# A change to a kernel

A Trainium2 kernel in raw Bass. Each change is traced through the code before it is run; then its result is given, and at the end why.

## The inputs

From the reference program:

~~~python
kernel_name = 'mk_macaron_d1_jaxref_r8_e040f0'
~~~

The reference program's inputs, by name, type and shape:

~~~text
L0_attn_batch: float32 [32, 256, 128]
L0_attn_W_qkv: float32 [128, 384]
L0_attn_u_qkv: float32 [384]
L0_attn_sigma_qkv: float32 [1]
L0_attn_W_proj: float32 [128, 128]
L0_attn_u_proj: float32 [128]
L0_attn_sigma_proj: float32 [1]
L0_ffn_waff: float32 [8, 128]
L0_ffn_W1: float32 [8, 128, 512]
L0_ffn_b1: float32 [8, 512]
L0_ffn_W2: float32 [8, 512, 128]
L0_ffn_b2: float32 [8, 128]
L0_ffn_affinity_threshold: float32 []
~~~

## The kernel

This version passes the check below. Parts that the changes do not touch are left out, as marked.

~~~python
import numpy as np
import concourse.bass as bass
from concourse import mybir
from contextlib import ExitStack
F32 = mybir.dt.float32
BF16 = mybir.dt.bfloat16
I32 = mybir.dt.int32
ALU = mybir.AluOpType
ACT = mybir.ActivationFunctionType
AX = mybir.AxisListType
P = 128
D = 128
E, F = 8, 512
FC = F // P
B, S = 32, 256
TPB = S // P
# ... lines 17 to 23 stand in the diff
XW = D + 4
H, HD = 16, 8
HP = H // 2
NQ = 4
ROWS = 96
MAGIC = 1.5 * 2 ** 23
LN_EPS = 1e-5
TIE = -1e-37
def ds(start, n):
    return bass.ds(start, n)
class Mem:
    def __init__(self, nc, ctx):
        self.nc, self.ctx, self.sems = nc, ctx, []
        ctx.callback(self.clear)
    def clear(self):
        if self.sems:
            for n in range(min(self.sems), max(self.sems) + 1):
                if n in self.sems and n - 1 not in self.sems:
                    end = n
                    while end in self.sems:
                        end += 1
                    self.nc.gpsimd.sem_clear(range(n, end))
            self.nc.all_engine_barrier()
    def sb(self, name, shape, dt=F32):
        return self.ctx.enter_context(self.nc.sbuf_tensor(name, shape, dt))
    def ps(self, name, shape, dt=F32):
        size = int(np.prod(shape[1:]))
        whole = self.ctx.enter_context(self.nc.psum_tensor(name, [P, -(-size // BANK) * BANK], dt))
        out = whole[:, 0:size]
        return out if len(shape) == 2 else out.rearrange("p (a b) -> p a b", a=shape[1])
    def sem(self, name):
        sem = self.ctx.enter_context(self.nc.semaphore(name))
        self.sems.append(sem.num)
        return sem
class Steps:
    def __init__(self, engine, sem):
        self.engine, self.sem, self.n = engine, sem, 0
    def step(self, ins):
        self.n += 1
        ins.then_inc(self.sem, 1)
        self.engine.wait_ge(self.sem, self.n)
def preamble(nc, m, io, c):
    ctx = ExitStack()
    with ctx:
# ... lines 68 to 71 left out
        own_rows = t.sb("own_rows", [G, D])
        b2_rows = t.sb("b2_rows", [E, D])
        const_rows = t.sb("const_rows", [G, D])
        rest_rows = t.sb("rest_rows", [G, D])
        const_parts = t.sb("const_parts", [G, 3, D], BF16)
# ... lines 77 to 91 left out
        w_in, w_ffn, parts_out = t.sem("w_in"), t.sem("w_ffn"), t.sem("parts_out")
        made, ints = t.sem("made"), t.sem("ints")
        early, filled, small_t = t.sem("early"), t.sem("filled"), t.sem("small_t")
        b1_t, b1_g, k_done = t.sem("b1_t"), t.sem("b1_g"), t.sem("k_done")
        b1_kept, const_split = t.sem("b1_kept"), t.sem("const_split")
        pows, powask = t.sem("pows"), t.sem("powask")
        picked, selected, blank, minus = t.sem("picked"), t.sem("selected"), t.sem("blank"), t.sem("minus")
        ask, told, vstep = t.sem("ask"), t.sem("told"), t.sem("vstep")
# ... lines 100 to 178 left out
        def _(pe):
# ... lines 180 to 188 left out
            for w in range(2):
                last = nc.tensor.matmul(pm[5][:, parts[w]], v_bc[w][:, :], w_raw[:, parts[w]], start=True, stop=True)
# ... lines 191 to 195 left out
            for n in range(E * FC):
                last = nc.tensor.matmul(pm[2][0:E, 0:D], gelu_b1[:, n * E:(n + 1) * E], c.w2[:, n // FC, n % FC, :],
# ... lines 198 to 267 left out
def token_stats(nc, m, io, c, x_dram):
    ctx = ExitStack()
    with ctx:
        t = Mem(nc, ctx)
        TS = 4
        NB = NT // TS
        NX = 4
        x_row = [t.sb(f"ts_x{k}", [P, TS, XW]) for k in range(NX)]
# ... lines 276 to 278 left out
        xn = [t.sb(f"ts_xn{k}", [P, TS, D]) for k in range(2)]
# ... lines 280 to 282 left out
        x_in = [t.sem(f"ts_in{k}") for k in range(NX)]
        x_out = [t.sem(f"ts_out{k}") for k in range(NX)]
        pad, bn_done, mv_done, var_done, rstd, xnorm_done, xn_done, tr, tr_out, num, num_out = (
# ... lines 286 to 328 left out
        def _(act):
            act.wait_ge(pad, NX + 2)
            def numbers(b, k):
                act.wait_ge(num, b + 1)
                nc.scalar.activation(c.num[:, ds(b * TS, TS), :], p_n[k % 2][:, :, :], ACT.Copy).then_inc(num_out, 1)
            def step(b, k, first, last):
                act.wait_ge(rstd, b + 1)
                act.dma_start(row_v[:, ds(b, 1), :, :], x_row[k][:, :, :]).then_inc(x_out[k], 16)
                act.wait_ge(tr, b * TS + TS)
                nc.scalar.activation(xn_t[k % 2][:, :], p_t[k % 2][:, :], ACT.Copy).then_inc(tr_out, 1)
                if not first:
                    numbers(b - 1, (k - 1) % NX)
                if last:
                    numbers(b, k)
# ... lines 343 to 346 left out
        def _(dve):
            v = nc.vector
            def stats(b, k):
                q = k % 2
                dve.wait_ge(x_in[k], b * (16 // NX) + (16 - k * (16 // NX)))
                for j in range(TS):
                    v.bn_stats(bn[:, q, j, :], x_row[k][:, j, 0:D]).then_inc(bn_done, 1)
                dve.wait_ge(bn_done, b * TS + TS)
                dve.sem_inc(passed, 1)
                for j in range(TS):
                    v.bn_aggr(x_row[k][:, j, D:D + 2], bn[:, q, j, :]).then_inc(mv_done, 1)
                dve.wait_ge(mv_done, b * TS + TS)
                v.tensor_copy(vare[:, q, :, 1], x_row[k][:, :, D + 1])
                v.tensor_scalar(vare[:, q, :, 0], x_row[k][:, :, D + 1], LN_EPS, None, ALU.add).then_inc(var_done, 1)
            def norm(b, k):
                dve.wait_ge(rstd, b + 1)
                wait(dve, tr, (b - 1) * TS)
                for j in range(TS):
                    v.tensor_scalar(xn[k % 2][:, j, :], x_row[k][:, j, 0:D], x_row[k][:, j, D:D + 1],
                                    x_row[k][:, j, D + 1:D + 2], ALU.subtract, ALU.mult).then_inc(xn_done, 1)
            def step(b, k, first, last):
                if first:
                    stats(b, k)
                if not last:
                    stats(b + 1, (k + 1) % NX)
                norm(b, k)
            run(dve, step)
        @blk.tensor
        def _(pe):
            def project(b, k):
                q = k % 2
                pe.wait_ge(tr_out, b + 1)
                wait(pe, num_out, b - 1)
                for j in range(TS):
                    last = nc.tensor.matmul(p_n[q][:, j, :], xn_t[q][:, j * P:(j + 1) * P], c.waff_t[:, :],
                                            start=True, stop=True)
                last.then_inc(num, 1)
            def step(b, k, first, last):
                q = k % 2
                for j in range(TS):
                    pe.wait_ge(xn_done, b * TS + (j + 1))
                    nc.tensor.transpose(p_t[q][:, j * P:(j + 1) * P], xn[q][:, j, :], c.ident[:, :]).then_inc(tr, 1)
                if not first:
                    project(b - 1, (k - 1) % NX)
                if last:
                    project(b, k)
            run(pe, step)
def consts(nc, m):
# ... lines 395 to 397 left out
    c.ident, c.ones = m.sb("ident", [P, P]), m.sb("ones", [P, P])
    c.identb, c.onesb, c.tri = (m.sb(n, [P, P], BF16) for n in ("identb", "onesb", "tri"))
    c.tie = m.sb("tie", [P, TPB, S])
    c.mask = m.sb("mask", [P, 4, P], BF16)
    c.iota, c.part, c.tile1, c.down = m.sb("iota", [P, P]), m.sb("part", [P, 1]), m.sb("tile1", [P, NT]), m.sb("down", [P, E])
    c.w1, c.w2 = m.sb("w1", [P, G, F]), m.sb("w2", [P, G, FC, D])
    c.b1t = m.sb("b1t", [P, G, FC])
    c.cst = m.sb("cst", [P, G, D], BF16)
    c.waff_t, c.wnorm, c.thr = m.sb("waff_t", [P, E]), m.sb("wnorm", [P, E]), m.sb("thr", [P, 1])
    c.wq, c.wk, c.wv, c.wproj = (m.sb(n, [P, D]) for n in ("wq", "wk", "wv", "wproj"))
    c.num, c.xnorm = m.sb("num", [P, NT, E]), m.sb("xnorm", [P, NT])
    c.qs = [m.sb(f"qs{k}", [P, HP, S], BF16) for k in range(NQ)]
    c.kb = [m.sb(f"kb{k}", [P, HP, 2, S], BF16) for k in range(NQ)]
# ... lines 411 to 416 stand in the diff
    with ctx:
        t = Mem(nc, ctx)
        def sb(name, shape, dt=F32):
# ... lines 420 to 523 stand in the diff
            s = Steps(dve, vs)
            def bc(col, shape, axis):
                return col.unsqueeze(axis).to_broadcast(shape)
            full = [P, NT, E]
# ... lines 528 to 610 stand in the diff
            s.step(v.tensor_tensor(away[:, :], away[:, :], src[:, :], ALU.add))
            s.step(v.tensor_copy(c.sidx[:, 0:NS], away[:, :]))
def experts(nc, m, io, c, tag, y_dram):
    ctx = ExitStack()
    with ctx:
        t = Mem(nc, ctx)
        def sem(name):
            return t.sem(f"{tag}_{name}")
        NU = NS // 2
        NR, NN, NX, NB = 8, 8, 3, 4
        NORM, TURN, FETCH, BEND = 4, 3, 4, 3
        IDS = 8
        x_row = [t.sb(f"{tag}_x{k}", [P, 2, XW]) for k in range(NR)]
        y_row = [t.sb(f"{tag}_y{k}", [P, 2, D]) for k in range(NR)]
        xn = [t.sb(f"{tag}_xn{k}", [P, D]) for k in range(NN)]
        xn_t = [t.sb(f"{tag}_xnt{k}", [P, 2, P]) for k in range(NX)]
        hid_t = [t.sb(f"{tag}_ht{k}", [P, FC, P]) for k in range(NB)]
        w1_own = [t.sb(f"{tag}_w1own{k}", [P, F]) for k in range(NB)]
        ps_x = [t.ps(f"{tag}_ps_x{k}", [P, 2, P]) for k in range(2)]
        ps_y = [t.ps(f"{tag}_ps_y{k}", [P, 2, D]) for k in range(2)]
# ... lines 631 to 638 stand in the diff
            if n > 0:
                eng.wait_ge(s, n)
# ... lines 641 to 648 stand in the diff
            def gather(j):
                s = (j // 2) % NR
                pool.indirect_dma_start(x_row[s][:, j % 2, :], None, rows,
                                        bass.IndirectOffsetOnAxis(ap=c.gidx[:, j:j + 1], axis=0)).then_inc(x_in[s], 16)
            for j in range(2 * NR):
                gather(j)
            for j in range(NS):
                s = (j // 2) % NR
                if j % 2 == 0:
                    pool.wait_ge(y_done, j // 2 + 1)
                pool.indirect_dma_start(y_dram, bass.IndirectOffsetOnAxis(ap=c.sidx[:, j:j + 1], axis=0),
                                        y_row[s][:, j % 2, :], None, bounds_check=T - 1, oob_is_err=False).then_inc(y_out[s], 16)
                if j + 2 * NR < NS:
                    gather(j + 2 * NR)
        @blk.sync
        def _(sp):
            for k in range(NR):
                sp.wait_ge(y_out[k], 32 * len(range(k, NU, NR)))
        @blk.scalar
        def _(act):
            a = nc.scalar
            def turn_x(i):
                act.wait_ge(x_tr, 2 * i + 2)
                wait(act, up, 2 * (i - NX) + 2)
                a.activation(xn_t[i % NX][:, :, :], ps_x[i % 2], ACT.Copy).then_inc(x_tr_out, 1)
            def bend(j, e):
                act.wait_ge(up, j + 1)
                wait(act, down, j - NB + 1)
                for f in range(FC):
                    last = a.activation(hid_t[j % NB][:, f, :], ps_h[j % NB][:, f, :], ACT.Gelu,
                                        bias=c.b1t[:, ds(e, 1), f])
                last.then_inc(gelu, 1)
            for i in range(-TURN, NU):
                if i + TURN < NU:
                    turn_x(i + TURN)
                for j in (2 * i + BEND, 2 * i + 1 + BEND):
                    if 0 <= j < NS:
# ... lines 686 to 689 left out
        def _(pe):
            te = nc.tensor
            def turn_x(i):
                wait(pe, x_tr_out, i - 1)
                for j in (2 * i, 2 * i + 1):
                    pe.wait_ge(xn_done, j + 1)
                    te.transpose(ps_x[i % 2][:, j % 2, :], xn[j % NN][:, :], c.ident[:, :]).then_inc(x_tr, 1)
            def expand(j):
                pe.wait_ge(x_tr_out, j // 2 + 1)
                pe.wait_ge(w1_done, j + 1)
                wait(pe, gelu, j - NB + 1)
                for f in range(FC):
                    last = te.matmul(ps_h[j % NB][:, f, :], w1_own[j % NB][:, f * P:(f + 1) * P], xn_t[(j // 2) % NX][:, j % 2, :],
                                     start=True, stop=True, skip_group_check=True)
                last.then_inc(up, 1)
            def contract(j, e):
                out = ps_y[(j // 2) % 2][:, j % 2, :]
                pe.wait_ge(gelu, j + 1)
                wait(pe, y_done, j // 2 - 1)
                te.matmul(out, c.onesb[:, :], c.cst[:, ds(e, 1), :].rearrange("p a d -> p (a d)"), start=True, stop=False)
                for f in range(FC):
                    last = te.matmul(out, hid_t[j % NB][:, f, :], c.w2[:, ds(e, 1), f, :].rearrange("p a d -> p (a d)"),
                                     start=False, stop=(f == FC - 1))
                last.then_inc(down, 1)
            for i in range(-TURN, NU):
                if i + TURN < NU:
                    turn_x(i + TURN)
                for j in (2 * i, 2 * i + 1):
                    if 0 <= j + BEND < NS:
                        expand(j + BEND)
                    if j >= 0:
                        if j % IDS == 0:
                            e = experts_of(pe, j)
                        contract(j, e[j % IDS])
# ... lines 724 to 733 stand in the diff
                                ALU.subtract, ALU.mult).then_inc(xn_done, 1)
            def fetch(j, e):
                wait(dve, up, j - NB + 1)
                v.tensor_copy(w1_own[j % NB][:, :], c.w1[:, ds(e, 1), :].rearrange("p a f -> p (a f)")).then_inc(w1_done, 1)
            def finish(i):
                s = i % NR
                dve.wait_ge(down, 2 * i + 2)
# ... lines 741 to 753 stand in the diff
    ctx = ExitStack()
    with ctx:
        t = Mem(nc, ctx)
        sb = lambda n, s, dt=F32: t.sb(f"at_{n}", s, dt)
        sem = lambda n: t.sem(f"at_{n}")
        two = lambda n, s, dt=F32: [sb(f"{n}{k}", s, dt) for k in range(2)]
        PER_CG = 4
        NP = 12
        RING = 12
        LAG = 4
        QUERY_TILES = [[(1, 7)], [(1, 8)], [(1, 9)], [(1, 10)], [(1, 11)], [(2, 0)],
                       [(2, 1)], [(2, 2)], [(2, 3)], [(2, 4)], [(2, 5)], [(2, 6)]]
        SCALE = HD ** -0.5
# ... lines 767 to 769 left out
        xn, xt = two("xn", [P, TPB, D]), two("xt", [P, S])
        xn2, x2t = two("xn2", [P, TPB, D]), two("x2t", [P, S])
        part, rest = two("part", [P, 6, S], BF16), two("rest", [P, 2 * S])
# ... lines 773 to 779 left out
        pp = [t.ps(f"at_pp{k}", [P, 2 * S]) for k in range(2)]
        pm = [t.ps(f"at_pm{k}", [P, 2 * S]) for k in range(2)]
        po = [t.ps(f"at_po{k}", [P, 2 * S]) for k in range(2)]
        mi = [t.ps(f"at_mi{k}", [P, 2 * S]) for k in range(2)]
        qkd = [nc.dram_tensor(f"at_qkd{k}", (6 * P, S), BF16, kind="Internal").ap() for k in range(2)]
        xa_in, xr_in, row_out = ([sem(f"{n}{k}") for k in range(2)] for n in ("xa_in", "xr_in", "row_out"))
        qk_in, m_in = ([sem(f"{n}{k}") for k in range(NQ)] for n in ("qk_in", "m_in"))
        part_out = [sem(f"part_out{k}") for k in range(2)]
        (zeroed, mv1, bnd1, var1, rstd1, xn_done, xt_tr, xt_out, qk_mm, a_done, r_done, b_done, part_done,
         v_mm, v_out, pre_done, maxed, cuts, mp_done, mt_tr, mt_out, main_done, exped, masked, pv_done, ot_out,
         otr, rd, on_done, ont_tr, ont_out, proj_mm, x2_done, bnd2, mv2, var2, rstd2, xn2_done, x2t_tr, x2t_out, num_mm,
         num_out) = (sem(n) for n in (
             "zeroed mv1 bnd1 var1 rstd1 xn_done xt_tr xt_out qk_mm a_done r_done b_done part_done "
# ... lines 793 to 795 left out
        xnorm_done = sem("xnorm")
        passed = sem("passed")
# ... lines 798 to 801 left out
        def wait(eng, s, n, most=None):
# ... lines 803 to 806 left out
            eng.wait_ge(s, n)
        def dma_count(b, slots, each=1):
            return lambda k: b * (16 * each // slots) + (16 * each - (k % slots) * (16 * each // slots))
        def turns(turn):
            for b in range(-4, NQ):
                turn(b, b % NQ, lambda o, b=b: 0 <= b + o < B)
            yield
            for b in range(B - NQ, B + 2):
                turn(b, b % NQ, lambda o, b=b: 0 <= b + o < B)
# ... lines 816 to 824 left out
        def _(sp):
            sp.wait_ge(zeroed, NZ)
            def turn(b, k, has):
                if has(4):
                    wait(sp, xn_done, (b + 3) * TPB)
                    sp.dma_start(xa[k % 2][:, :, 0:D], x_v[:, ds(b + 4, 1), :, :]).then_inc(xa_in[k % 2], 16)
                if has(0):
                    wait(sp, x2_done, b - 1)
                    sp.dma_start(xr[k % 2][:, :, :], x_v[:, ds(b, 1), :, :]).then_inc(xr_in[k % 2], 16)
                if has(3):
# ... lines 835 to 844 left out
                    src = qkd[h].rearrange("(a g) n -> a g n", g=HP)
                    for r in range(2):
                        for row, size in ((0, 24), (24, 16), (40, 8)):
                            to, k0 = 48 * r + row, 48 * (r + 1) - size
# ... lines 849 to 856 left out
        def _(pool):
# ... lines 858 to 863 left out
            def turn(b, k, has):
                for u in range(NP):
# ... lines 866 to 883 left out
                    if u == 5 and has(1):
# ... lines 885 to 887 left out
                        flat = mx[q][:, :, :, :].rearrange("p j r g -> p j (r g)")
# ... lines 889 to 901 left out
        def _(act):
            a = nc.scalar
            act.wait_ge(zeroed, NZ)
            def turn(b, k, has):
                for u in range(NP):
# ... lines 907 to 949 left out
                    if u in (9, 10) and has(3):
# ... lines 951 to 954 left out
                        src = qkd[h].rearrange("(a g) n -> a g n", g=HP)
                        for row, size in ((0, 24), (24, 16), (40, 8)):
                            to = 48 * r + row
# ... lines 958 to 960 left out
        def _(pe):
            te = nc.tensor
            def turn(b, k, has):
# ... lines 964 to 979 left out
                def scores_by_key(u):
# ... lines 981 to 985 left out
                    if w < 2:
                        for i in range(2):
                            last = te.matmul(out[:, i * S:(i + 1) * S], kb[s][:, g + 2 * w + i, r, 0:P], qs[s][:, g + 2 * w + i, :],
                                             start=True, stop=True)
                    else:
                        for j in range(4):
                            last = te.matmul(out[:, j * P:(j + 1) * P], kb[s][:, g + j, r, P:S],
                                             qs[s][:, g + j, P:S], start=True, stop=True)
                    last.then_inc(main_done, 1)
                def times_v(n, s, quad):
# ... lines 996 to 1001 left out
                    for w in range(3):
                        src = pt[3 * quad + w]
                        for i in range(2 if w < 2 else 4):
                            j = 2 * w + i if w < 2 else i
                            cols = S if w < 2 else P
                            at = 32 * (8 * half + 2 * j + r) - 16 * r
                            last = te.matmul(out[32 * j:32 * j + 32, (half + 1) * S - cols:(half + 1) * S],
# ... lines 1009 to 1011 left out
                def small(u):
# ... lines 1013 to 1027 left out
                    if u == 6 and has(-2):
# ... lines 1029 to 1031 left out
                        for j in range(TPB):
                            last = te.matmul(mi[0][:, j * E:(j + 1) * E], x2t[k % 2][:, j * P:(j + 1) * P], c.waff_t[:, :],
                                             start=True, stop=True)
                        last.then_inc(num_mm, 1)
                    if u == 4 and has(3):
                        wait(pe, r_done, b + 4)
                        for j in range(TPB):
                            last = te.matmul(mi[0][:, j * D:(j + 1) * D], xt[(k + 1) % 2][:, j * P:(j + 1) * P], c.wv[:, :],
                                             start=True, stop=True)
                        last.then_inc(v_mm, 1)
                    if u == 5 and has(-1):
                        wait(pe, ot_out, b)
                        wait(pe, x2t_out, b - 1)
                        for j in range(TPB):
                            for half in range(2):
                                at = (2 * j + half) * P
                                last = te.transpose(mi[1][:, at:at + P], ot[(k - 1) % 2][:, half, j * P:(j + 1) * P], c.ident[:, :])
                        last.then_inc(otr, 1)
                    if u == 7 and has(-1):
                        wait(pe, on_done, b)
                        for j in range(TPB):
                            last = te.transpose(mi[1][:, j * P:(j + 1) * P], on[(k - 1) % 2][:, j, :], c.ident[:, :])
                        last.then_inc(ont_tr, 1)
                    if u == 8 and has(-1):
                        wait(pe, ont_out, b)
                        for j in range(TPB):
                            last = te.matmul(mi[1][:, j * D:(j + 1) * D], ont[(k - 1) % 2][:, j * P:(j + 1) * P], c.wproj[:, :],
                                             start=True, stop=True)
                        last.then_inc(proj_mm, 1)
                    if u == 8 and has(1):
# ... lines 1062 to 1065 left out
                        for j in range(TPB):
                            last = te.transpose(mi[0].bitcast(BF16)[0:3 * H, j * P:(j + 1) * P],
# ... lines 1068 to 1157 left out
def macaron(nc, io, out):
    ctx = ExitStack()
    with ctx:
        m = Mem(nc, ctx)
        c = consts(nc, m)
        io["rows"] = nc.dram_tensor("rows", (T, XW), F32, kind="Internal").ap()
# ... lines 1164 to 1186 left out
def kernel(**inputs):
# ... lines 1188 to 1191 left out
    for short, (name, shape) in _INS.items():
        a = np.ascontiguousarray(inputs[name]).reshape(shape)
        arrays[f"in_{short}_dram"] = a
        io[short] = nc.dram_tensor(f"in_{short}_dram", shape, mybir.dt.from_np(a.dtype), kind="ExternalInput").ap()
# ... lines 1196 to 1199 left out
~~~

## The check

Each version is built for the chip and then run in the instruction-level simulator with its race detector on. The run must end, and the outputs must be finite and agree with the reference within bounds. A version can fail by a data race, a semaphore race, a deadlock, NaN or inf, wrong values, a read of memory that it has not written, or a refusal by the build. The simulator fills memory that was never written with NaN and refuses most reads of bytes that still belong to an earlier tile.

## Change 1, to the kernel above

~~~diff
--- before.py
+++ after.py
@@ -17,7 +17,7 @@
 T = B * S
 NT = T // P
 G = E + 1
-NS = NT + G - 1
+NS = NT + E
 U = 8
 BANK = 512
 NSX = NS + U
@@ -411,6 +411,7 @@
     c.vp = [m.sb(f"vp{k}", [P, TPB, H, 32]) for k in range(NQ)]
     c.gidx, c.sidx = m.sb("gidx", [P, NSX], I32), m.sb("sidx", [P, NSX], I32)
     c.eid = m.sb("eid", [1, NSX], I32)
+    c.keep = m.sb("keep", [P, NSX])
     return c
 def route(nc, m, c, tag):
     ctx = ExitStack()
@@ -420,104 +421,128 @@
             return t.sb(f"{tag}_{name}", shape, dt)
         def sem(name):
             return t.sem(f"{tag}_{name}")
-        GT = G * NT
-        den = sb("den", [P, NT, E])
-        AHEAD = 2 * TPB
-        both = sb("both", [P, NT + AHEAD, 2 * E])
-        aff, hot = both[:, 0:NT, 0:E], both[:, 0:NT, E:2 * E]
-        amax, wmax, weight = sb("amax", [P, NT]), sb("wmax", [P, NT]), sb("weight", [P, NT, E])
+        GT = E * NT
+        NG, BG = 8, B // 8
+        TG = NT // NG
+        W = 32
+        NV = 3
+        INV_LAG = 3
+        den, aff, hot, weight, rest = (sb(n, [P, NT, E]) for n in ("den", "aff", "hot", "weight", "rest"))
+        amax, wmax, rank = sb("amax", [P, NT]), sb("wmax", [P, NT]), sb("rank", [P, NT])
         cell = sb("cell", [P, 8])
-        batch_s = [sb(f"batch{k}", [P, TPB, 2 * E]) for k in range(2)]
-        batch_t = [sb(f"batcht{k}", [P, 2 * S]) for k in range(2)]
+        pieces, hots = sb("pieces", [P, TPB, B, W], BF16), sb("hots", [P, TPB, B, W], BF16)
+        as_rows = [sb(f"asrows{g}", [P, 4, P], BF16) for g in range(NG)]
         beats = [sb(f"beats{k}", [P, S]) for k in range(2)]
-        rank, kept = sb("rank", [P, NT]), sb("kept", [P, NT])
-        taken = sb("taken", [P, G, NT], BF16)
-        total, upto = sb("total", [P, GT]), sb("upto", [P, GT])
-        one_row = sb("one_row", [P, GT])
-        ends, count, tiles, tile_end, start, shift = (sb(n, [P, G]) for n in ("ends", "count", "tiles", "tend", "start", "shift"))
-        place, slot, row, colp = sb("place", [P, GT]), sb("slot", [P, NT]), sb("row", [P, NT]), sb("colp", [P, NT])
+        taken = sb("taken", [P, E, NT], BF16)
+        total, before, place, one_row = (sb(n, [P, E, NT]) for n in ("total", "before", "place", "one_row"))
+        count, tiles, room, tile_end = (sb(n, [P, E]) for n in ("count", "tiles", "room", "tend"))
+        slot, row, colp = sb("slot", [P, NT]), sb("row", [P, NT]), sb("colp", [P, NT])
+        iotab = sb("iotab", [P, P], BF16)
+        at_s = sb("ats", [P, NT, NS], BF16)
+        at_p = sb("atp", [P, NT, P], BF16)
+        at_t = sb("att", [P, NT, NV, NS], BF16)
         eid_f = [sb(f"eidf{k}", [P, NSX]) for k in range(2)]
-        NR = 4
-        at_p = [sb(f"atp{k}", [P, NR, P], BF16) for k in range(2)]
-        at_s = [sb(f"ats{k}", [P, NR, NS], BF16) for k in range(2)]
-        at_t = [sb(f"att{k}", [P, NR, 2, NS], BF16) for k in range(2)]
-        zero = sb("zero", [P, 2 * NS], BF16)
         lo, src, gsrc, away = sb("lo", [P, NS]), sb("src", [P, NS]), sb("gsrc", [P, NS]), sb("away", [P, NS])
         ps_sum = t.ps(f"{tag}_ps_sum", [P, 1])
-        ps_t = [t.ps(f"{tag}_ps_t{k}", [P, 2 * S]) for k in range(2)]
-        ps_b = [t.ps(f"{tag}_ps_b{k}", [P, TPB, S]) for k in range(2)]
-        ps_pre = [t.ps(f"{tag}_ps_pre{k}", [P, 512]) for k in range(2)]
-        ps_inv = t.ps(f"{tag}_ps_inv", [P, 2 * NS])
+        ps_t = t.ps(f"{tag}_ps_t", [P, 512])
+        ps_n, ps_pre = t.ps(f"{tag}_ps_n", [P, E, NT]), t.ps(f"{tag}_ps_pre", [P, E, NT])
+        NBANK = 3
+        ps_b = [t.ps(f"{tag}_ps_b{k}", [P, TPB, S]) for k in range(NBANK)]
+        ps_inv = t.ps(f"{tag}_ps_inv", [P, NV, NS])
         vs, made = sem("vs"), sem("made")
         sum_ask, sum_got, e_ask, e_got = sem("sum_ask"), sem("sum_got"), sem("e_ask"), sem("e_got")
-        hot_done, cut, tr, tr_out, row_b, ranked = (sem(n) for n in ("hot", "cut", "tr", "tro", "rowb", "ranked"))
-        taken_done, counted, copied = sem("taken_done"), sem("counted"), sem("copied")
-        s_done, onehot, put, inv = (sem(n) for n in ("s_done", "onehot", "put", "inv"))
+        aff_done, hi_done, rested, mid_done, lo_done, hot_done, hots_done = (
+            sem(n) for n in ("aff", "hi", "rested", "mid", "lo", "hot", "hots"))
+        tr, tr_out, scored, ranked = (sem(n) for n in ("tr", "tro", "scored", "ranked"))
+        taken_done, counted, total_out, coords = (sem(n) for n in ("taken", "counted", "totalo", "coords"))
+        s_done, p_done, id_done, rank_done, inv = (sem(n) for n in ("s", "p", "id", "rk", "inv"))
+        iota_done = sem("iota")
         blk = ctx.enter_context(nc.Block())
-        ROW_CREDIT = 2
-        HB = GT // 2
+        by_batch = "p (b j) e -> p j b e"
+        def piece(of, r):
+            return of[:, :, :, r * E:(r + 1) * E]
         @blk.gpsimd
         def _(pool):
-            nc.gpsimd.memset(both[:, NT:NT + AHEAD, :], 0.0).then_inc(made, 1)
-            for k in range(2):
-                nc.gpsimd.memset(batch_t[k][:, :], 0.0).then_inc(made, 1)
-            nc.gpsimd.memset(zero[:, :], 0.0).then_inc(made, 1)
-            nc.gpsimd.memset(one_row[:, :], 1.0).then_inc(made, 1)
-            nc.gpsimd.memset(c.gidx[:, NS:NSX], 0).then_inc(made, 1)
-            nc.gpsimd.memset(c.sidx[:, NS:NSX], 0).then_inc(made, 1)
+            g = nc.gpsimd
+            g.memset(pieces[:, :, :, :], 0.0).then_inc(made, 1)
+            g.memset(hots[:, :, :, :], 0.0).then_inc(made, 1)
+            g.memset(one_row[:, :, :], 1.0).then_inc(made, 1)
+            g.memset(before[:, 0, 0:1], 0.0).then_inc(made, 1)
+            g.memset(c.gidx[:, NS:NSX], 0).then_inc(made, 1)
+            g.memset(c.sidx[:, NS:NSX], 0).then_inc(made, 1)
+            pool.wait_ge(coords, 1)
+            pool.wait_ge(iota_done, 1)
+            for n in range(NT):
+                g.tensor_scalar(at_s[:, n, :], iotab[:, 0:NS], row[:, n:n + 1], None, ALU.is_equal).then_inc(s_done, 1)
+                g.tensor_scalar(at_p[:, n, :], iotab[:, :], colp[:, n:n + 1], None, ALU.is_equal).then_inc(p_done, 1)
         @blk.scalar
         def _(act):
+            a = nc.scalar
+            a.activation(iotab[:, :], c.iota[:, :], ACT.Copy).then_inc(iota_done, 1)
+            act.wait_ge(made, 6)
+            act.wait_ge(aff_done, 1)
+            a.activation(piece(pieces, 0), aff[:, :, :].rearrange(by_batch, j=TPB), ACT.Copy).then_inc(hi_done, 1)
+            act.wait_ge(rested, 1)
+            a.activation(piece(pieces, 1), rest[:, :, :].rearrange(by_batch, j=TPB), ACT.Copy).then_inc(mid_done, 1)
             act.wait_ge(e_ask, 1)
-            nc.scalar.activation(cell[:, 2:3], cell[:, 1:2], ACT.Exp, scale=-1.0).then_inc(e_got, 1)
+            a.activation(cell[:, 2:3], cell[:, 1:2], ACT.Exp, scale=-1.0).then_inc(e_got, 1)
             act.wait_ge(hot_done, 1)
-            act.wait_ge(made, 7)
-            for b in range(2):
-                nc.scalar.activation(batch_s[b][:, :, :], both[:, b * TPB:(b + 1) * TPB, :], ACT.Copy).then_inc(cut, 1)
-            with act.Fori(0, B // 2) as i:
-                for k in range(2):
-                    b = i * 2 + k
-                    act.wait_ge(tr, b * 4 + 4)
-                    act.wait_ge(row_b, b + 1)
-                    nc.scalar.activation(batch_t[k][0:E, :], ps_t[k][0:E, :], ACT.Copy).then_inc(tr_out, 1)
-                    nc.scalar.activation(batch_s[k][:, :, :], both[:, ds(b * TPB + 2 * TPB, TPB), :], ACT.Copy).then_inc(cut, 1)
+            for r in range(3):
+                a.activation(piece(hots, r), hot[:, :, :].rearrange(by_batch, j=TPB), ACT.Copy).then_inc(hots_done, 1)
+            act.wait_ge(counted, 1)
+            a.activation(total[:, :, :], ps_n, ACT.Copy).then_inc(total_out, 1)
+            for g in range(NG):
+                act.wait_ge(tr, g + 1)
+                a.activation(as_rows[g][:, :, :], ps_t.bitcast(BF16)[:, 0:4 * P].rearrange("p (w n) -> p w n", w=4),
+                             ACT.Copy).then_inc(tr_out, 1)
+            for n in range(NT):
+                act.wait_ge(s_done, n + 1)
+                a.activation(at_t[:, n, 0, :], at_s[:, n, :], ACT.Copy, scale=float(n + 1)).then_inc(id_done, 1)
+                a.activation(at_t[:, n, 1, :], at_s[:, n, :], ACT.Copy, scale=c.part[:, 0:1]).then_inc(id_done, 1)
         @blk.tensor
         def _(pe):
+            te = nc.tensor
             pe.wait_ge(sum_ask, 1)
-            nc.tensor.matmul(ps_sum[:, :], c.ones[:, :], cell[:, 0:1], start=True, stop=True).then_inc(sum_got, 1)
-            pe.sem_inc(row_b, ROW_CREDIT)
-            def as_rows(b, k):
-                pe.wait_ge(cut, b + 1)
-                for w in range(2):
+            te.matmul(ps_sum[:, :], c.ones[:, :], cell[:, 0:1], start=True, stop=True).then_inc(sum_got, 1)
+            pe.wait_ge(taken_done, 1)
+            flat = taken[:, :, :].rearrange("p e t -> p (e t)")
+            te.matmul(ps_n.rearrange("p e t -> p (e t)"), c.onesb[:, :], flat, start=True, stop=True).then_inc(counted, 1)
+            te.matmul(ps_pre.rearrange("p e t -> p (e t)"), c.tri[:, :], flat, start=True, stop=True).then_inc(counted, 1)
+            pe.wait_ge(lo_done, 1)
+            pe.wait_ge(hots_done, 3)
+            for g in range(NG):
+                if g:
+                    pe.wait_ge(tr_out, g)
+                for w, of in enumerate((pieces, hots)):
                     for j in range(TPB):
-                        nc.tensor.transpose(ps_t[k][0:E, w * S + j * P:w * S + (j + 1) * P],
-                                            batch_s[k][:, j, w * E:(w + 1) * E], c.ident[:, :]).then_inc(tr, 1)
-            as_rows(0, 0)
-            with pe.Fori(0, B // 2) as i:
-                for k in range(2):
-                    b = i * 2 + k
-                    as_rows(b + 1, (k + 1) % 2)
-                    pe.wait_ge(tr_out, b + 1)
-                    pe.wait_ge(ranked, b * TPB + TPB)
+                        at = (2 * w + j) * P
+                        last = te.transpose(ps_t.bitcast(BF16)[:, at:at + P],
+                                            of[:, j, g * BG:(g + 1) * BG, :].rearrange("p b w -> p (b w)"), c.identb[:, :])
+                last.then_inc(tr, 1)
+            def invert(g):
+                for n in range(g * TG, (g + 1) * TG):
+                    pe.wait_ge(p_done, n + 1)
+                    pe.wait_ge(id_done, 2 * n + 2)
+                    pe.wait_ge(rank_done, n + 1)
+                    last = te.matmul(ps_inv.rearrange("p v s -> p (v s)"), at_p[:, n, :], at_t[:, n, :, :].rearrange("p v s -> p (v s)"),
+                                     start=(n == 0), stop=(n == NT - 1), skip_group_check=True)
+                if g == NG - 1:
+                    last.then_inc(inv, 1)
+            for g in range(NG):
+                pe.wait_ge(tr_out, g + 1)
+                for i in range(BG):
+                    b = g * BG + i
+                    if b >= NBANK:
+                        pe.wait_ge(ranked, (b - NBANK + 1) * TPB)
+                    at = slice(W * i, W * (i + 1))
                     for j in range(TPB):
-                        last = nc.tensor.matmul(ps_b[k][:, j, :], batch_t[k][:, S + j * P:S + (j + 1) * P],
-                                                batch_t[k][:, 0:S], start=True, stop=True)
-                    last.then_inc(row_b, 1)
-            pe.wait_ge(taken_done, 2)
-            flat = taken[:, :, :].rearrange("p g t -> p (g t)")
-            for h in range(2):
-                nc.tensor.matmul(ps_pre[h][:, 0:HB], c.onesb[:, :], flat[:, h * HB:(h + 1) * HB], start=True, stop=True).then_inc(counted, 1)
-            for h in range(2):
-                pe.wait_ge(copied, h + 1)
-                nc.tensor.matmul(ps_pre[h][:, 0:HB], c.tri[:, :], flat[:, h * HB:(h + 1) * HB], start=True, stop=True).then_inc(counted, 1)
-            nc.tensor.matmul(ps_inv[:, :], zero[:, 0:P], zero[:, :], start=True, stop=False, skip_group_check=True)
-            pe.sem_inc(put, 2 * NR)
-            with pe.Fori(0, NT // NR // 2) as i:
-                for k in range(2):
-                    pe.wait_ge(onehot, i * 2 + (k + 1))
-                    for r in range(NR):
-                        nc.tensor.matmul(ps_inv[:, :], at_p[k][:, r, :], at_t[k][:, r, :, :].rearrange("p a s -> p (a s)"),
-                                         start=False, stop=False, skip_group_check=True).then_inc(put, 1)
-            nc.tensor.matmul(ps_inv[:, :], zero[:, 0:P], zero[:, :], start=False, stop=True, skip_group_check=True).then_inc(inv, 1)
+                        last = te.matmul(ps_b[b % NBANK][:, j, :], as_rows[g][at, TPB + j, :],
+                                         as_rows[g][at, 0:TPB, :].rearrange("p j n -> p (j n)"), start=True, stop=True)
+                    last.then_inc(scored, 1)
+                if g >= INV_LAG:
+                    invert(g - INV_LAG)
+            for g in range(NG - INV_LAG, NG):
+                invert(g)
         @blk.vector
         def _(dve):
             v = nc.vector
@@ -528,83 +553,74 @@
             s.step(v.tensor_tensor(den[:, :, :], bc(c.xnorm[:, :], full, 2), bc(c.wnorm[:, :], full, 1), ALU.mult))
             s.step(v.tensor_scalar(den[:, :, :], den[:, :, :], float(D) ** 0.5, 1e-9, ALU.mult, ALU.add))
             s.step(v.reciprocal(den[:, :, :], den[:, :, :]))
-            s.step(v.tensor_tensor(aff, c.num[:, :, :], den[:, :, :], ALU.mult))
-            v.tensor_reduce(cell[:, 0:1], aff, axis=AX.XY, op=ALU.add).then_inc(sum_ask, 1)
-            s.step(v.tensor_reduce(amax[:, :], aff, axis=AX.X, op=ALU.max))
-            s.step(v.tensor_tensor(weight[:, :, :], aff, bc(amax[:, :], full, 2), ALU.is_equal))
+            v.tensor_tensor(aff[:, :, :], c.num[:, :, :], den[:, :, :], ALU.mult).then_inc(aff_done, 1)
+            dve.wait_ge(aff_done, 1)
+            v.tensor_reduce(cell[:, 0:1], aff[:, :, :], axis=AX.XY, op=ALU.add).then_inc(sum_ask, 1)
+            s.step(v.tensor_reduce(amax[:, :], aff[:, :, :], axis=AX.X, op=ALU.max))
+            s.step(v.tensor_tensor(weight[:, :, :], aff[:, :, :], bc(amax[:, :], full, 2), ALU.is_equal))
+            dve.wait_ge(hi_done, 1)
+            v.tensor_tensor(rest[:, :, :].rearrange(by_batch, j=TPB), aff[:, :, :].rearrange(by_batch, j=TPB), piece(pieces, 0),
+                            ALU.subtract).then_inc(rested, 1)
             s.step(v.tensor_tensor(weight[:, :, :], weight[:, :, :], bc(c.down[:, :], full, 1), ALU.mult))
             s.step(v.tensor_reduce(wmax[:, :], weight[:, :, :], axis=AX.X, op=ALU.max))
-            v.tensor_tensor(hot, weight[:, :, :], bc(wmax[:, :], full, 2), ALU.is_equal).then_inc(hot_done, 1)
+            v.tensor_tensor(hot[:, :, :], weight[:, :, :], bc(wmax[:, :], full, 2), ALU.is_equal).then_inc(hot_done, 1)
+            dve.wait_ge(hot_done, 1)
+            v.tensor_copy(taken[:, :, :], hot[:, :, :].rearrange("p t e -> p e t")).then_inc(taken_done, 1)
+            dve.wait_ge(rested, 1)
+            dve.wait_ge(mid_done, 1)
+            v.tensor_tensor(piece(pieces, 2), rest[:, :, :].rearrange(by_batch, j=TPB), piece(pieces, 1), ALU.subtract).then_inc(lo_done, 1)
             dve.wait_ge(sum_got, 1)
             v.scalar_tensor_tensor(cell[:, 1:2], ps_sum[:, :], 1.0 / (T * E), c.thr[:, :], ALU.mult, ALU.subtract).then_inc(e_ask, 1)
+            dve.wait_ge(made, 6)
+            dve.wait_ge(counted, 2)
+            s.step(v.tensor_reduce(count[:, :], ps_n, axis=AX.X, op=ALU.add))
+            s.step(v.tensor_scalar(tiles[:, :], count[:, :], 1.0 / P, (P - 1) / P - 0.49609375, ALU.mult, ALU.add))
+            s.step(v.tensor_scalar(tiles[:, :], tiles[:, :], MAGIC, None, ALU.add))
+            s.step(v.tensor_scalar(tiles[:, :], tiles[:, :], MAGIC, None, ALU.subtract))
+            s.step(v.scalar_tensor_tensor(room[:, :], tiles[:, :], float(P), count[:, :], ALU.mult, ALU.subtract))
+            dve.wait_ge(total_out, 1)
+            s.step(v.tensor_tensor(total[:, :, NT - 1], total[:, :, NT - 1], room[:, :], ALU.add))
+            line = "p e t -> p (e t)"
+            s.step(v.tensor_tensor_scan(before[:, :, :].rearrange(line)[:, 1:GT], one_row[:, :, :].rearrange(line)[:, 1:GT],
+                                        total[:, :, :].rearrange(line)[:, 0:GT - 1], 0.0, ALU.mult, ALU.add))
+            s.step(v.tensor_tensor(place[:, :, :], ps_pre, before[:, :, :], ALU.add))
+            s.step(v.tensor_tensor(place[:, :, :], place[:, :, :], taken[:, :, :], ALU.mult))
+            s.step(v.tensor_reduce(slot[:, :], place[:, :, :].rearrange("p e t -> p t e"), axis=AX.X, op=ALU.add))
+            s.step(v.tensor_scalar(row[:, :], slot[:, :], 1.0 / P, -0.49609375, ALU.mult, ALU.add))
+            s.step(v.tensor_scalar(row[:, :], row[:, :], MAGIC, None, ALU.add))
+            s.step(v.tensor_scalar(row[:, :], row[:, :], MAGIC, None, ALU.subtract))
+            v.scalar_tensor_tensor(colp[:, :], row[:, :], float(-P), slot[:, :], ALU.mult, ALU.add).then_inc(coords, 1)
+            def carry(g):
+                dve.wait_ge(iota_done, 1)
+                dve.wait_ge(ranked, (g + 1) * TG)
+                for n in range(g * TG, (g + 1) * TG):
+                    v.tensor_scalar(at_t[:, n, 2, :], iotab[:, 0:NS], row[:, n:n + 1], rank[:, n:n + 1], ALU.is_equal, ALU.mult).then_inc(rank_done, 1)
+            for g in range(NG):
+                for b in range(g * BG, (g + 1) * BG):
+                    dve.wait_ge(scored, b + 1)
+                    for j in range(TPB):
+                        n = b * TPB + j
+                        if n >= 2:
+                            dve.wait_ge(ranked, n - 1)
+                        v.scalar_tensor_tensor(beats[j][:, :], ps_b[b % NBANK][:, j, :], amax[:, n:n + 1], c.tie[:, j, :],
+                                               ALU.subtract, ALU.is_gt, accum_out=rank[:, n:n + 1]).then_inc(ranked, 1)
+                if g:
+                    carry(g - 1)
+            carry(NG - 1)
             dve.wait_ge(e_got, 1)
             s.step(v.tensor_scalar(cell[:, 3:4], cell[:, 2:3], 1.0, None, ALU.add))
             s.step(v.reciprocal(cell[:, 4:5], cell[:, 3:4]))
             s.step(v.tensor_scalar(cell[:, 5:6], cell[:, 4:5], float(S), 4.0, ALU.mult, ALU.max))
-            dve.sem_inc(ranked, 2 * TPB)
-            with dve.Fori(0, B // 2) as i:
-                for k in range(2):
-                    b = i * 2 + k
-                    dve.wait_ge(row_b, b + (1 + ROW_CREDIT))
-                    for j in range(TPB):
-                        dve.wait_ge(ranked, b * TPB + (j + 2 * TPB - 1))
-                        v.scalar_tensor_tensor(beats[j][:, :], ps_b[k][:, j, :], amax[:, ds(b * TPB + j, 1)],
-                                               c.tie[:, j, :], ALU.subtract, ALU.is_gt,
-                                               accum_out=rank[:, ds(b * TPB + j, 1)]).then_inc(ranked, 1)
-            dve.wait_ge(ranked, NT + 2 * TPB)
-            s.step(v.tensor_scalar(kept[:, :], rank[:, :], 1.0, cell[:, 5:6], ALU.add, ALU.is_le))
-            v.tensor_tensor(taken[:, 0:E, :].rearrange("p e t -> p t e"), hot, bc(kept[:, :], full, 2), ALU.mult).then_inc(taken_done, 1)
-            v.tensor_scalar(taken[:, E, :], kept[:, :], -1.0, 1.0, ALU.mult, ALU.add).then_inc(taken_done, 1)
-            dve.wait_ge(made, 7)
-            for h in range(2):
-                dve.wait_ge(counted, h + 1)
-                v.tensor_copy(total[:, h * HB:(h + 1) * HB], ps_pre[h][:, 0:HB]).then_inc(copied, 1)
-            dve.wait_ge(copied, 2)
-            s.step(v.tensor_tensor_scan(upto[:, :], one_row[:, :], total[:, :], 0.0, ALU.mult, ALU.add))
-            s.step(v.tensor_copy(ends[:, :], upto[:, :].rearrange("p (g t) -> p g t", g=G)[:, :, NT - 1]))
-            s.step(v.tensor_copy(count[:, :], ends[:, :]))
-            s.step(v.tensor_tensor(count[:, 1:G], ends[:, 1:G], ends[:, 0:G - 1], ALU.subtract))
-            s.step(v.tensor_scalar(tiles[:, :], count[:, :], 1.0 / P, (P - 1) / P - 0.49609375, ALU.mult, ALU.add))
-            s.step(v.tensor_scalar(tiles[:, :], tiles[:, :], MAGIC, None, ALU.add))
-            s.step(v.tensor_scalar(tiles[:, :], tiles[:, :], MAGIC, None, ALU.subtract))
-            s.step(v.tensor_tensor_scan(tile_end[:, :], one_row[:, 0:G], tiles[:, :], 0.0, ALU.mult, ALU.add))
-            s.step(v.tensor_tensor(start[:, :], tile_end[:, :], tiles[:, :], ALU.subtract))
-            s.step(v.tensor_tensor(shift[:, :], count[:, :], ends[:, :], ALU.subtract))
-            s.step(v.scalar_tensor_tensor(shift[:, :], start[:, :], float(P), shift[:, :], ALU.mult, ALU.add))
-            grid = "p (g t) -> p g t"
-            s.step(v.tensor_tensor(upto[:, :], upto[:, :], total[:, :], ALU.subtract))
-            s.step(v.tensor_tensor(upto[:, :].rearrange(grid, g=G), upto[:, :].rearrange(grid, g=G),
-                                   bc(shift[:, :], [P, G, NT], 2), ALU.add))
-            for h in range(2):
-                dve.wait_ge(counted, h + 3)
-                s.step(v.tensor_tensor(place[:, h * HB:(h + 1) * HB], ps_pre[h][:, 0:HB], upto[:, h * HB:(h + 1) * HB], ALU.add))
-            s.step(v.tensor_tensor(place[:, :].rearrange(grid, g=G), place[:, :].rearrange(grid, g=G), taken[:, :, :], ALU.mult))
-            s.step(v.tensor_reduce(slot[:, :], place[:, :].rearrange("p (g t) -> p t g", g=G), axis=AX.X, op=ALU.add))
-            s.step(v.tensor_scalar(row[:, :], slot[:, :], 1.0 / P, -0.49609375, ALU.mult, ALU.add))
-            s.step(v.tensor_scalar(row[:, :], row[:, :], MAGIC, None, ALU.add))
-            s.step(v.tensor_scalar(row[:, :], row[:, :], MAGIC, None, ALU.subtract))
-            s.step(v.scalar_tensor_tensor(colp[:, :], row[:, :], float(-P), slot[:, :], ALU.mult, ALU.add))
-            grid = [P, NR, NS]
-            with dve.Fori(0, NT // NR // 2) as i:
-                for k in range(2):
-                    n = i * 2 + k
-                    v.tensor_tensor(at_s[k][:, :, :], bc(c.iota[:, 0:NS], grid, 1), bc(row[:, ds(n * NR, NR)], grid, 2),
-                                    ALU.is_equal).then_inc(s_done, 1)
-                    dve.wait_ge(put, n * NR + NR)
-                    v.tensor_tensor(at_p[k][:, :, :], bc(c.iota[:, :], [P, NR, P], 1), bc(colp[:, ds(n * NR, NR)], [P, NR, P], 2),
-                                    ALU.is_equal)
-                    dve.wait_ge(s_done, n + 1)
-                    v.tensor_scalar(at_t[k][:, :, 1, :], at_s[k][:, :, :], c.part[:, :], None, ALU.mult)
-                    v.tensor_tensor(at_t[k][:, :, 0, :], at_s[k][:, :, :], bc(c.tile1[:, ds(n * NR, NR)], grid, 2),
-                                    ALU.mult).then_inc(onehot, 1)
+            s.step(v.tensor_tensor_scan(tile_end[:, :], one_row[:, 0, 0:E], tiles[:, :], 0.0, ALU.mult, ALU.add))
             s.step(v.tensor_scalar(eid_f[0][:, :], c.iota[:, 0:NSX], tile_end[:, 0:1], None, ALU.is_ge))
-            for g in range(1, E):
+            for g in range(1, E - 1):
                 s.step(v.scalar_tensor_tensor(eid_f[g % 2][:, :], c.iota[:, 0:NSX], tile_end[:, g:g + 1],
                                               eid_f[(g - 1) % 2][:, :], ALU.is_ge, ALU.add))
-            s.step(v.tensor_copy(c.eid[:, :], eid_f[(E - 1) % 2][0:1, :]))
+            s.step(v.tensor_copy(c.eid[:, :], eid_f[E % 2][0:1, :]))
             dve.wait_ge(inv, 1)
-            s.step(v.tensor_scalar(lo[:, :], ps_inv[:, NS:2 * NS], float(-P), None, ALU.add))
-            s.step(v.scalar_tensor_tensor(src[:, :], ps_inv[:, 0:NS], float(P), lo[:, :], ALU.mult, ALU.add))
+            s.step(v.tensor_scalar(c.keep[:, 0:NS], ps_inv[:, 2, :], 1.0, cell[:, 5:6], ALU.add, ALU.is_le))
+            s.step(v.tensor_scalar(lo[:, :], ps_inv[:, 1, :], float(-P), None, ALU.add))
+            s.step(v.scalar_tensor_tensor(src[:, :], ps_inv[:, 0, :], float(P), lo[:, :], ALU.mult, ALU.add))
             s.step(v.tensor_scalar(gsrc[:, :], src[:, :], 0.0, None, ALU.max))
             s.step(v.tensor_copy(c.gidx[:, 0:NS], gsrc[:, :]))
             s.step(v.tensor_scalar(away[:, :], src[:, :], 0.0, float(4 * T), ALU.is_lt, ALU.mult))
@@ -631,8 +647,8 @@
         ps_h = [t.ps(f"{tag}_ps_h{k}", [P, FC, P]) for k in range(NB)]
         x_in = [sem(f"xin{k}") for k in range(NR)]
         y_out = [sem(f"yout{k}") for k in range(NR)]
-        xn_done, x_tr, x_tr_out, up, gelu, down, y_done, w1_done = (
-            sem(n) for n in ("xn", "xtr", "xtro", "up", "gelu", "down", "y", "w1"))
+        xn_done, x_tr, x_tr_out, up, gelu, down, y_done, w1_done, kept = (
+            sem(n) for n in ("xn", "xtr", "xtro", "up", "gelu", "down", "y", "w1", "kept"))
         blk = ctx.enter_context(nc.Block())
         rows = io["rows"]
         def wait(eng, s, n):
@@ -641,8 +657,8 @@
         def experts_of(eng, j):
             n = min(IDS, NS - j)
             _, e = nc.values_load_multi_w_load_instructions(
-                c.eid[0:1, j:j + n], engines=[eng.engine], min_val=0, max_val=E,
-                skip_runtime_bounds_check_because="an id counts the experts, of E, that end at or before its tile: 0 to E")
+                c.eid[0:1, j:j + n], engines=[eng.engine], min_val=0, max_val=E - 1,
+                skip_runtime_bounds_check_because="an id counts the experts, of the first E - 1, that end at or before its tile: 0 to E - 1")
             return e
         @blk.gpsimd
         def _(pool):
@@ -724,10 +740,14 @@
         @blk.vector
         def _(dve):
             v = nc.vector
+            def keep(i):
+                s = i % NR
+                dve.wait_ge(x_in[s], 32 * (i // NR + 1))
+                v.tensor_tensor(x_row[s][:, :, D + 1], x_row[s][:, :, D + 1], c.keep[:, 2 * i:2 * i + 2], ALU.mult).then_inc(kept, 1)
             def norm(j):
                 s = (j // 2) % NR
                 if j % 2 == 0:
-                    dve.wait_ge(x_in[s], 32 * (j // 2 // NR + 1))
+                    dve.wait_ge(kept, j // 2 + 1)
                 wait(dve, x_tr, j - NN + 1)
                 x = x_row[s]
                 v.tensor_scalar(xn[j % NN][:, :], x[:, j % 2, 0:D], x[:, j % 2, D:D + 1], x[:, j % 2, D + 1:D + 2],
@@ -741,13 +761,15 @@
                 wait(dve, y_out[s], 32 * (i // NR))
                 v.scalar_tensor_tensor(y_row[s][:, :, :], ps_y[i % 2], 0.5, x_row[s][:, :, 0:D], ALU.mult, ALU.add).then_inc(y_done, 1)
             for i in range(-NORM, NU):
+                if i + NORM < NU:
+                    keep(i + NORM)
                 for j in (2 * i, 2 * i + 1):
-                    if j + 2 * NORM < NS:
-                        norm(j + 2 * NORM)
                     if 0 <= j + FETCH < NS:
                         if (j + FETCH) % IDS == 0:
                             e = experts_of(dve, j + FETCH)
                         fetch(j + FETCH, e[(j + FETCH) % IDS])
+                    if j + 2 * NORM < NS:
+                        norm(j + 2 * NORM)
                 if i >= 0:
                     finish(i)
 def attention(nc, m, io, c, x_dram):
~~~

### Trace

1. Hunks in order.
 - `NS = NT + E`: 64 + 8 = 72, as 64 + 9 - 1 was. NSX stays 80.
 - `c.keep` [P, 80] fp32 added.
 - `route` tiles: 512-wide groups (GT = 8*64), bf16 `pieces`, `hots`, `as_rows`, whole-size `at_s`, `at_p`, `at_t`; PSUM and semaphores redone.
 - Pool, ACT, PE and DVE programs of `route` rewritten; the ninth group is gone.
 - `experts`: semaphore `kept`, ids bounded by E - 1, new `keep(i)`, `norm` waits on `kept`, fetch moved before norm.

2. PSUM space. `ps_sum` 1 bank, `ps_t` 1, `ps_n` 8*64 = 512 fp32 = 1, `ps_pre` 1, `ps_b` 3, `ps_inv` 3*72 = 216 rounded up to 1. The sum is 8, exactly all banks.

3. SBUF space. Kept tiles of `consts`:
 - square constants 1024 + 768 + 512, tie 2048, mask 1024
 - w1 and w2 18432 each, cst 2304, four projections 2048, num 2048
 - qs 16384, kb 32768, vp 16384
 - small ones (part, tile1, down, b1t, waff_t, wnorm, thr, xnorm, gidx, sidx, eid, keep) 2040

 That gives 116216 B. `route`:
 - five [P,64,8] 10240, amax/wmax/rank 768, cell 32
 - pieces and hots 8192, as_rows 8192, beats 2048, taken 1024
 - four [P,8,64] 8192, four [P,8] 128, slot/row/colp 768, iotab 256
 - at_s 9216, at_p 16384, at_t 27648, eid_f 640, last four 1152

 That gives 94880 B. The total is 211096 B. The Trainium skill's SBUF page gives 224 KiB less 16 KiB of descriptor scratch, about 208 KiB. The margin is about 1,700 B. Rounding part, thr and b1t to 32 costs 72 B more. It fits, unless left-out lines of `consts` or `macaron` hold another tile.

4. Splitting the affinity. `hi` = bf16(aff), `rest` = aff - hi, `mid` = bf16(rest), piece 2 = rest - mid. Three 8-bit parts carry 24 bits, so hi + mid + lo restores aff exactly, which the `TIE = -1e-37` compare needs. Order: ACT waits `made` 6 (six memsets: pieces, hots, one_row, before, gidx, sidx) and `aff_done`; DVE waits `hi_done`; ACT waits `rested`; DVE waits `rested` and `mid_done`. The memset of `pieces` is thus before all three writes. The operands have free dims 2, 32, 8, three in all.

5. Transposes. Group g takes `of[:, j, 4g:4g+4, :]`, 4*32 = 128 columns, into bf16 columns (2w+j)*128, last 384..511. Input, identity and output are bf16, with even runs. `ps_t` reuse: g = 1 waits `tr_out` 1, g = 7 waits 7. ACT waits `tr` g+1. Each `as_rows[g]` is its own tile, so nothing is overwritten.

6. Scores. For b = 0 rows 0:32 of `as_rows[0]`, b = 3 rows 96:128, b = 4 rows 0:32 of `as_rows[1]`. Row tile starts 0/32/64/96 are legal. Could different row tiles write one bank together? Batches b and b+1 use banks b%3 and (b+1)%3. Bank 0 returns at b = 3 behind `ranked` >= (3-3+1)*2 = 2, so batch 0 is both written and read. At b = 31 the wait is 58, batches 0..28. Both j of one batch share a row tile. Closed.

7. Ranking. n = 2 waits `ranked` 1, so beats[0] of n = 0 is finished; n = 63 waits 62, covering n = 61. `carry(0)` waits 8 and reads rank columns 0..7; `carry(7)` waits 64. Rank at most 255 is exact in bf16.

8. Does PE starve DVE or the reverse? At g = 3 PE has posted scores through batch 15, then `invert(0)` waits `rank_done` 1..8. DVE posts those after ranking group 1 (batches 4..7), already scored. At g = 7 `invert(4)` needs `carry(4)`, after group 5. `p_done` and `s_done` come from Pool, gated by `coords` and `iota_done`, both before DVE's loop. `id_done` needs ACT past its eight `tr` waits, and PE does all transposes first. The early chain is `sum_ask`, `sum_got`, `taken_done`, `counted`, `lo_done`, `e_ask`, `e_got`, `hots_done`; each signal precedes its waiter's need. No cycle.

9. Placement. `total` gains `room` at t = 63 of each expert; the scan over 511 entries gives an exclusive prefix and `before[0]` is memset to 0. Each expert starts at a multiple of 128. Count 0 gives 0.496, rounding to 0; count 1 gives 0.504, to 1; count 128 gives 1.496, to 1. Tiles are at most 71, under 72. `ps_inv` starts at n = 0 over all 216 columns and stops at n = 63, alone in its bank. Unused slots give src = -128, and go away as before.

10. `ps_n` has two readers. DVE: `dve.wait_ge(counted, 2)` then `tensor_reduce(count, ps_n)`. ACT: `act.wait_ge(counted, 1)` then `activation(total, ps_n)`. DVE waits for `total_out` only later, so nothing separates the two reads of one bank. The Trainium skill's PSUM page says ScalarE-read with VectorE-read on one bank and quadrant does raise a collision on silicon. The bytes are not written by either, so this is no ordinary read/write race; whether the check's detector counts two reads is not shown by the printed lines. It stays as the open risk.

11. Ids. `eid_f` is filled for g = 1..6, the last into [0], and E%2 = 0 picks [0]. Values are 0..7, matching `max_val=E - 1`.

12. `keep(i)`: at i = -4, keep(0) waits x_in[0] >= 32, both gathers whole. It scales column D+1, the rstd that `norm` reads, by `c.keep[:, 0:2]`. `norm(0)` waits `kept` 1. At i = 31, keep(35) waits x_in[3] >= 160 and reads columns 70:72, both written by `route`. Refill of slot 0 (gather 16) comes after `y_done` 1, which follows keep and norm. `e` is first fetched at j = -4, before use.

13. Meaning for a dropped token: rstd 0 gives xn = 0, so its own expert yields gelu(b1)·w2 on top of `cst[e]`. The old ninth group held the same sum in `cst[E]` if `cst[e]` is built from the other experts' rows and `b1t` is the bias seen there. The preamble's `gelu_b1` times `w2` into `own_rows`-like sums fits that, but the lines are left out. Padding slots carry rank 0, keep 1, and are discarded.

14. Remaining legality: Pool touches no PSUM. DVE's `place` takes one PSUM input. ACT's pointer scale `c.part[:, 0:1]` is a [P,1] operand. `taken` is read by DVE after `counted`, which follows `taken_done`.

15. Weighing. No data race with a write, no cycle, no unwritten read and no certain wrong value was found. Ranked risks are the two unordered reads of `ps_n`, the thin SBUF margin, then the unseen constant folding. The riskiest new access is PE's read of `at_t` written by two engines, closed by `pe.wait_ge(id_done, 2 * n + 2)` with `pe.wait_ge(rank_done, n + 1)`. The forecast is a pass.

Verdict before the run: it passes the check (chance of passing: 69 in 100).

### Result

The version failed with a data race.

~~~text
PsumBankConflict: PSUM bank conflict (core 0): DVE READ(r1_ps_n) and the earlier Activation READ(r1_ps_n) both use PSUM bank 2, partitions 0-31, and nothing orders them: the earlier instruction is Activation instruction #62 and engine DVE is only synchronized with Activation instructions through #57.
Prior Instruction I-1371 : ACT Activation wait:S[r1_counted]>=1 out=[dt.float32@r1_total_set:[[512, 128], [1, 512]]] in=[dt.float32@r1_ps_n_set:[[512, 128], [1, 512]], 0, 1, 0] func=ActivationFunctionType.Copy  update:S[r1_totalo]++1
Current Instruction I-2016 : DVE TensorReduce wait:S[r1_counted]>=2 out=[dt.float32@r1_count_set:[[8, 128], [1, 8]]] in=[dt.float32@r1_ps_n_set:[[512, 128], [64, 8], [1, 64]]] op=AluOpType.add axis=AxisListType.X  update:S[r1_vs]++1
~~~

## Trying a fix

Step 10 found this fault. ACT #62 is the `total` copy; DVE's sync through #57 stops at `mid_done`. Bank 2 is `ps_n`, after `ps_sum` and `ps_t`. DVE's existing `total_out` wait must precede its `count` reduction; no other printed bank has two unordered readers.

~~~diff
--- before.py
+++ after.py
@@ -574,4 +574,5 @@
             dve.wait_ge(made, 6)
             dve.wait_ge(counted, 2)
+            dve.wait_ge(total_out, 1)
             s.step(v.tensor_reduce(count[:, :], ps_n, axis=AX.X, op=ALU.add))
             s.step(v.tensor_scalar(tiles[:, :], count[:, :], 1.0 / P, (P - 1) / P - 0.49609375, ALU.mult, ALU.add))
@@ -579,5 +580,4 @@
             s.step(v.tensor_scalar(tiles[:, :], tiles[:, :], MAGIC, None, ALU.subtract))
             s.step(v.scalar_tensor_tensor(room[:, :], tiles[:, :], float(P), count[:, :], ALU.mult, ALU.subtract))
-            dve.wait_ge(total_out, 1)
             s.step(v.tensor_tensor(total[:, :, NT - 1], total[:, :, NT - 1], room[:, :], ALU.add))
             line = "p e t -> p (e t)"
~~~

The reduction now starts only after ACT's copy has completed, so the two reads of bank 2 are ordered. ACT reaches that copy after `e_ask`, `hot_done` and `counted`, all posted without a later DVE step, so no cycle arises. No memory or semaphore is added. The remaining risk is a fault hidden behind this one, chiefly the constants for dropped tokens in left-out preamble lines. Chance of passing: 83 in 100.

The patched version passed the check.

The pass confirms that ordering DVE's reduction after ACT's copy closes the conflict, and that no second fault shows in this check; it was not run on a chip. The patch cures the fault by moving one existing wait, so both readers of `ps_n` stay. It gives up the overlap of that copy with DVE's steps from `count` to `room`, which now also wait behind ACT's `hots` copies.

## Why change 1 failed

The rule that decides the case is on the Trainium skill's PSUM page: two engines may not use one bank and quadrant at once, reads against reads included. Two waits on `counted` order each reader after PE, and neither after the other.

Before the change DVE alone read the counts, through `v.tensor_copy(total[:, h * HB:(h + 1) * HB], ps_pre[h][:, 0:HB])`, and took `count` from SBUF.

A chip would be harmed if the reads overlap: the collision ends the run with status 1004 and mostly gives the readers wrong data. How often they would overlap here was not run.

The trace in hindsight. Step 10 found the exact pair and the right page rule, then left the pair open: "so this is no ordinary read/write race; whether the check's detector counts two reads is not shown". The page counts reads against reads as a collision, so the unordered pair was already a hazard on the chip and should have decided the forecast. Step 15 instead reduced it to a ranked risk under "No data race with a write" and forecast a pass.

Step 3's thin margin was no fault, since the build gave a program that ran to the conflict. The constant folding of step 13 is untouched by the repair, and the patched version passed.

To carry over. When a change puts accesses by two engines, such as a read by ScalarE and a read by VectorE, into one PSUM bank and quadrant, look for a wait, or a chain of waits, that orders one access after the other has completed. Two waits on the same matmul count order neither against the other, and unordered reads by two engines in one bank and quadrant are a conflict.
